# A change to a kernel

A Trainium2 kernel in raw Bass. Each change is traced through the code before it is run; then its result is given, and at the end why.

## The inputs

From the reference program:

~~~python
kernel_name = 'mk_gnn_preln_d4_gnn_r32_9dce5c'
~~~

The reference program's inputs, by name, type and shape:

~~~text
x: float32 [3125, 256]
src: int32 [53125]
dst: int32 [53125]
edge_type_8: int32 [53125]
edge_weight: float32 [53125]
L0_gnn_weight: float32 [256, 256]
L1_gnn_weight: float32 [8, 8192]
L2_gnn_Wq: float32 [256, 256]
L2_gnn_Wk: float32 [256, 256]
L2_gnn_Wv: float32 [256, 256]
L2_gnn_Wo_w: float32 [256, 256]
L2_gnn_Wo_b: float32 [256]
L2_gnn_ln1_g: float32 [256]
L2_gnn_ln1_b: float32 [256]
L2_gnn_ln2_g: float32 [256]
L2_gnn_ln2_b: float32 [256]
L2_gnn_ffn_w1: float32 [256, 512]
L2_gnn_ffn_b1: float32 [512]
L2_gnn_ffn_w2: float32 [512, 256]
L2_gnn_ffn_b2: float32 [256]
L3_gnn_W: float32 [8, 256, 32]
L3_gnn_a: float32 [8, 64]
~~~

## The kernel

This version passes the check below. Parts that the changes do not touch are left out, as marked.

~~~python
from contextlib import ExitStack
import concourse.bass as bass
from concourse import mybir
from concourse.alu_op_type import AluOpType as ALU
ACT = mybir.ActivationFunctionType
AX = mybir.AxisListType
F32 = mybir.dt.float32
I32 = mybir.dt.int32
BF16 = mybir.dt.bfloat16
P = 128
N = 3125
D = 256
# ... lines 13 to 16 left out
NT = N // NP
NTP = NT + 1
EC = -(-E // P)
ET = (E + NT * (P - 1)) // P + 1
G = 5
NG = 4
ITER = ET // (G * NG)
# ... lines 24 to 31 left out
T = G * NG
MW = D + H
assert ET == ITER * G * NG and N == NT * NP
class Link:
    def __init__(self, eng, sem):
        self.eng, self.sem, self.n = eng, sem, 0
    def __call__(self, ins):
        self.n += 1
        ins.then_inc(self.sem, 1)
        self.eng.wait_ge(self.sem, self.n)
def build(nc, x, src, dst, edge_type_8, edge_weight, L0_gnn_weight, L1_gnn_weight, L2_gnn_Wq, L2_gnn_Wk,
# ... lines 43 to 51 left out
    rel_table = dram("rel_table", [NTP * NP * H, D])
    key_table = dram("key_table", [NTP * NP, D])
    value_table = dram("value_table", [NTP * NP, D])
    wh_table = dram("wh_table", [NTP * NP, D])
    s1_table = dram("s1_table", [NTP * NP, H])
    score_rows = dram("score_rows", [SQ * H, P])
    prob_rows = dram("prob_rows", [SQ * H, P])
    with top:
        def sb(ctx, name, shape, dt=F32):
            return ctx.enter_context(nc.sbuf_tensor(name, shape, dt))
# ... lines 62 to 74 left out
        X = sb(top, "X", [NP, NTP, D])
        acc = sb(top, "acc", [NP, NTP, MW])
        table = sb(top, "table", [NP, NTP, D])
        ident = sb(top, "ident", [P, P])
        iota_f = sb(top, "iota_f", [P, P])
        iota_p = sb(top, "iota_p", [P, 1])
        ones = sb(top, "ones", [P, P])
        own_s = sb(top, "own_s", [1, ET], I32)
        own_d = sb(top, "own_d", [1, ET], I32)
        meta = sb(top, "meta", [P, ET, 4])
        rel_idx = sb(top, "rel_idx", [P, ET], I32)
        src_idx = sb(top, "src_idx", [P, ET], I32)
        slot_idx = sb(top, "slot_idx", [P, ET], I32)
        ldst = sb(top, "ldst", [P, ET])
        lsrc = sb(top, "lsrc", [P, ET])
        rstd = sb(top, "rstd", [NP, NTP])
        nmr = sb(top, "nmr", [NP, NTP])
        def constants_and_edges():
            with ExitStack() as c:
                srcn, dstn, typn = (sb(c, n, [P, EC], I32) for n in ("srcn", "dstn", "typn"))
# ... lines 95 to 100 left out
                before = sb(c, "before", [P, P])
# ... lines 102 to 116 left out
                offs = sb(c, "offs", [1, ET], I32)
# ... lines 118 to 120 left out
                (s_set, s_in, s_const, s_ch, s_pe, s_cnt, s_end, s_rows, s_seq, s_x, s_ld, s_off, s_ready, s_tr, s_trc,
                 s_fill, s_ld2) = (sem(c, "e_" + n) for n in
                            "set in const ch pe cnt end rows seq x ld off ready tr trc fill ld2".split())
                q = ET // 4
                tiles = edges.rearrange("e (o f) -> e o f", o=1)
                def load_rows(eng, half, done):
                    with eng.Fori(0, ET // 8) as i:
                        js = [i * 8 + (half * 4 + k) for k in range(4)]
                        at = [eng.value_load(offs[0:1, bass.ds(j, 1)], min_val=0, max_val=E) for j in js]
                        for j, off in zip(js, at):
                            eng.dma_start(meta[:, bass.ds(j, 1), :], tiles[bass.ds(off, P), :, :]).then_inc(done, 16)
                with nc.Block() as block:
# ... lines 133 to 138 left out
                    def _(pool):
# ... lines 140 to 142 left out
                        k(g.iota(iota_f[:, :], [[1, P]], base=0, channel_multiplier=0, **exact))
# ... lines 144 to 147 left out
                        k(g.affine_select(out=before[:, :], in_=ones[:, :], pattern=[[1, P]], compare_op=ALU.is_gt,
                                          fill=0.0, base=0, channel_multiplier=-1))
                        k(g.affine_select(out=upto[:, :], in_=ones[:, :], pattern=[[1, P]], compare_op=ALU.is_ge,
                                          fill=0.0, base=0, channel_multiplier=-1))
                        k(g.affine_select(out=ident[:, :], in_=ident[:, :], pattern=[[1, P]], compare_op=ALU.not_equal,
                                          fill=1.0, base=0, channel_multiplier=-1))
                    @block.sync
                    def _(sp):
# ... lines 156 to 167 left out
                        with sp.Fori(0, ITER) as i:
# ... lines 169 to 183 left out
                        sp.wait_ge(s_seq, 16 * (3 + ITER + 8))
# ... lines 185 to 207 left out
                    def _(dve):
# ... lines 209 to 239 left out
                        with dve.Fori(0, NT) as b:
                            at = b * 6 + n0
                            tile = iota_f[:, bass.ds(b, 1)]
# ... lines 243 to 277 left out
                        with dve.Fori(0, NT) as b:
                            v.tensor_scalar(tmp[:, :], bins[:, :], iota_f[:, bass.ds(b, 1)], first[:, bass.ds(b, 1)],
# ... lines 280 to 318 left out
        def moments(of, tag):
            with ExitStack() as c:
                st = sb(c, tag + "st", [NP, NTP, 6])
                s_st, s_sq, s_ch = (sem(c, tag + n) for n in ("s_st", "s_sq", "s_ch"))
                with nc.Block() as block:
                    @block.vector
                    def _(dve):
                        v = nc.vector
                        with dve.Fori(0, NTP) as t:
                            v.bn_stats(st[:, bass.ds(t, 1), :].rearrange("p t f -> p (t f)"),
                                       of[:, bass.ds(t, 1), 0:D].rearrange("p t f -> p (t f)")).then_inc(s_st, 1)
                        dve.wait_ge(s_st, NTP)
# ... lines 331 to 346 left out
        def project(tag, w, width, units, put, store=None, copies=2, stores=1, rows=None):
            with ExitStack() as c:
# ... lines 349 to 351 left out
                pT = [ps(c, f"{tag}pT{s}", [P, 2, 256]) for s in range(2)]
                pO = [ps(c, f"{tag}pO{s}", [P, banks * 512]) for s in range(2)]
                s_h, s_t, s_c, s_o, s_e, s_d = ([sem(c, f"{tag}{n}{s}") for s in range(2)]
                                                for n in ("s_h", "s_t", "s_c", "s_o", "s_e", "s_d"))
                U, C = units, copies
# ... lines 357 to 366 stand in the diff
                                else:
                                    nc.scalar.activation(h[:, s, :], rows[:, bass.ds(t, 1), 0:D].rearrange("p t f -> p (t f)"),
                                                         ACT.Copy).then_inc(s_h[s], 1)
# ... lines 370 to 393 stand in the diff
                                        for k, rhs in parts:
                                            ins = nc.tensor.matmul(pO[z][0:NP, n0:n1], hT[:, s, k, :], rhs,
                                                                   start=k == parts[0][0], stop=k == parts[-1][0])
# ... lines 397 to 418 stand in the diff
            with ExitStack() as c:
                wt = sb(c, "w0", [P, 2, D])
                load_all([(wt[:, :, :], L0_gnn_weight.rearrange("(k p) n -> p k n", p=P))], "w0")
                moments(X, "a0")
# ... lines 423 to 429 stand in the diff
        def layer1_in():
            with ExitStack() as c:
                wt = sb(c, "w1", [P, 2, H, P])
                ry = sb(c, "ry", [NP, 2, H, 2, P])
                s_z = sem(c, "w1z")
# ... lines 435 to 440 left out
                load_all([(wt[(b % 4) * DH:(b % 4 + 1) * DH, b // 4, :, (b % 4) * DH:(b % 4 + 1) * DH], blocks[b])
                          for b in range(H)], "w1")
                moments(X, "a1")
                def w(u, n0, n1):
                    return [(u, wt[:, u, n0 // P:n1 // P, :])]
# ... lines 446 to 453 stand in the diff
                            nc.scalar.activation(o, i, ACT.Copy).then_inc(s_e[u], 1)
                        else:
                            nc.vector.tensor_copy(o, i).then_inc(s_e[u], 1)
# ... lines 457 to 463 stand in the diff
        def layer2_in():
            with ExitStack() as c:
                wt = sb(c, "w2", [P, 2, 3 * D])
                kv = sb(c, "kv", [NP, 2, 2 * D])
                load_all([(wt[:, :, i * D:(i + 1) * D], a.rearrange("(k p) n -> p k n", p=P))
                          for i, a in enumerate((L2_gnn_Wk, L2_gnn_Wv, L2_gnn_Wq))], "w2")
# ... lines 470 to 485 stand in the diff
                project("d2", whole(wt), 3 * D, 1, put, store, stores=2)
        def layer3_in():
            with ExitStack() as c:
                wt = sb(c, "w3", [P, 2, D + 2 * H])
                av = sb(c, "av", [P, H, 2 * DH])
# ... lines 491 to 501 left out
                            for i in range(2):
                                go(nc.vector.tensor_tensor(wa[:, :, :], wt[:, k, 0:D].rearrange("p (h d) -> p h d", h=H),
                                                           av[:, :, i * DH:(i + 1) * DH], ALU.mult))
                                go(nc.vector.tensor_reduce(wt[:, k, D + i * H:D + (i + 1) * H], wa[:, :, :], AX.X, ALU.add))
                moments(X, "a3")
# ... lines 507 to 520 stand in the diff
                project("d3", whole(wt), D + 2 * H, 1, put, store, stores=2)
        def load_all(pairs, tag):
            with ExitStack() as c:
                s_l = sem(c, tag + "ld")
                with nc.Block() as block:
# ... lines 526 to 530 left out
        def add_sums(tag):
            with ExitStack() as c:
                s_a = sem(c, tag + "a")
                with nc.Block() as block:
                    @block.vector
                    def _(dve):
                        nc.vector.tensor_tensor(X[:, 0:NT, :], X[:, 0:NT, :], acc[:, 0:NT, 0:D], ALU.add).then_inc(s_a, 1)
                        dve.wait_ge(s_a, 1)
                        nc.vector.memset(acc[:, :, :], 0.0).then_inc(s_a, 1)
        regs = {e.engine: [e.alloc_register(f"own_{k}_{i}") for i in range(G)]
                for k, e in (("pe", nc.tensor), ("dve", nc.vector))}
        def owners(eng, own, it, q, hi):
            eng.reg_load(regs[eng.engine], own[0:1, bass.ds(it * T + q * G, G)])
            return [eng.snap(r, min_val=0, max_val=hi) for r in regs[eng.engine]]
        def scatter_by_source():
            with ExitStack() as c:
                bl = sb(c, "bl", [NP, NG, G * P])
                oht = sb(c, "oht", [NP, NG, G * P])
# ... lines 549 to 554 stand in the diff
                    sem(c, "sc_" + n) for n in "oht_made idx_made expanded messaged s_d".split())
                with nc.Block() as block:
                    @block.sync
                    def _(sp):
                        with sp.Fori(0, ITER) as it:
# ... lines 560 to 564 left out
                    def _(dve):
                        v = nc.vector
                        dve.sem_inc(oht_made, NG)
                        with dve.Fori(0, ITER) as it:
                            for q in range(NG):
                                dve.wait_ge(bl_in[q], it * 16 + 16)
# ... lines 571 to 577 stand in the diff
                    @block.tensor
                    def _(pe):
                        pe.sem_inc(expanded, T)
                        with pe.Fori(0, ITER) as it:
                            for q in range(NG):
                                own = owners(pe, own_d, it, q, NT)
                                pe.wait_ge(oht_made, it * NG + (NG + q + 1))
                                for i in range(G):
                                    n = q * G + i
                                    pe.wait_ge(messaged, it * T + (T + n - 1))
                                    nc.tensor.matmul(pE[n % 2][:, 0:D], oht[:, q, i * P:(i + 1) * P],
                                                     table[:, bass.ds(own[i], 1), :], start=True, stop=True
                                                     ).then_inc(expanded, 1)
                    @block.scalar
                    def _(act):
# ... lines 593 to 599 stand in the diff
                                    nc.scalar.activation(msg[:, q, i, 0:D], pE[n % 2][:, 0:D], ACT.Copy,
                                                         scale=meta[:, bass.ds(it * T + n, 1), 2]).then_inc(messaged, 1)
                    @block.gpsimd
                    def _(pool):
# ... lines 604 to 609 stand in the diff
                                pool.wait_ge(messaged, it * T + (T + (q + 1) * G))
                                pool.wait_ge(s_d, it * NG + (q + 2))
                                nc.gpsimd.tensor_tensor(dummy[:, :], dummy[:, :], dummy[:, :], ALU.add).then_inc(s_d, 1)
                                for i in range(G):
                                    nc.gpsimd.indirect_dma_start(
# ... lines 615 to 621 stand in the diff
                msg = sb(c, tag + "msg", [P, NG, G, MW])
                oh = sb(c, tag + "oh", [P, T, NP])
                idx = sb(c, tag + "idx", [P, NG, G], I32)
                prows = sb(c, tag + "prows", [10 * H, 2, P])
                pcols = sb(c, tag + "pcols", [P, T, H])
                dummy = sb(c, tag + "dummy", [1, 1], I32)
                pM = [ps(c, f"{tag}pM{i}", [P, 512]) for i in range(G)]
                pT = [ps(c, f"{tag}pT{i}", [P, 512]) for i in range(2)]
                filled = [sem(c, f"{tag}filled{q}") for q in range(NG)]
                p_in = [sem(c, f"{tag}p_in{k}") for k in range(2)]
                idx_made, oh_made, summed, added, turned, copied, prepared, s_d = (
                    sem(c, tag + n) for n in "idx_made oh_made summed added turned copied prepared s_d".split())
                table_of, index = gather or (None, None)
                fill = 16 * (G if gather else 1)
                with nc.Block() as block:
                    @block.sync
                    def _(sp):
                        if probs or not gather:
# ... lines 640 to 646 stand in the diff
                                    for q in range(NG):
                                        sp.wait_ge(summed, it * T + (q + 1) * G)
                                        sp.dma_start(msg[:, q, :, :], by_src[bass.ds((it * T + q * G) * P, G * P), :]
                                                     .rearrange("(t p) f -> p t f", p=P)).then_inc(filled[q], 16)
                    @block.gpsimd
                    def _(pool):
                        if gather:
                            nc.gpsimd.memset(dummy[:, :], 0).then_inc(s_d, 1)
                            with pool.Fori(0, ITER) as it:
                                for q in range(NG):
                                    pool.wait_ge(idx_made, it * NG + (q + 1))
                                    pool.wait_ge(summed, it * T + (q + 1) * G)
                                    pool.wait_ge(s_d, it * NG + (q + 1))
                                    nc.gpsimd.tensor_tensor(dummy[:, :], dummy[:, :], dummy[:, :], ALU.add).then_inc(s_d, 1)
                                    for i in range(G):
                                        nc.gpsimd.indirect_dma_start(
                                            msg[:, q, i, 0:D], None, table_of,
# ... lines 664 to 687 stand in the diff
                                                        ).then_inc(turned, 1)
                            for q in range(NG):
                                pe.wait_ge(filled[q], it * fill + fill)
                                pe.wait_ge(oh_made, it * NG + (q + 1))
                                for i in range(G):
                                    n = q * G + i
                                    pe.wait_ge(added, it * T + (n + 1))
                                    nc.tensor.matmul(pM[i][0:NP, 0:width], oh[:, n, :], msg[:, q, i, 0:width],
                                                     start=True, stop=True).then_inc(summed, 1)
                    @block.vector
                    def _(dve):
                        v = nc.vector
                        def add(it, q):
                            node_tile = owners(dve, own, it, q, NT)
                            for i in range(G):
                                n = q * G + i
                                dve.wait_ge(summed, it * T + (T + n + 1))
                                dve.wait_ge(added, it * T + (n + G))
# ... lines 706 to 717 stand in the diff
                                    v.tensor_copy(msg[:, q, :, D:MW], pq).then_inc(prepared, 1)
                                    place = ldst[:, at].unsqueeze(2)
                                elif gather:
                                    place = ldst[:, at].unsqueeze(2)
                                else:
                                    dve.wait_ge(filled[q], it * fill + fill)
                                    place = msg[:, q, :, D:D + 1]
                                o = oh[:, q * G:(q + 1) * G, :]
                                if weighted:
                                    for i in range(G):
                                        j = bass.ds(it * T + (q * G + i), 1)
                                        ins = v.tensor_scalar(oh[:, q * G + i, :], iota_f[:, 0:NP], ldst[:, j], meta[:, j, 2],
                                                              ALU.is_equal, ALU.mult)
                                else:
                                    ins = v.tensor_tensor(o, iota_f[:, 0:NP].unsqueeze(1).to_broadcast([P, G, NP]),
# ... lines 733 to 737 left out
        def scores(tag, table_of, width):
            dots = width == D
            with ExitStack() as c:
# ... lines 741 to 744 left out
                idx = sb(c, tag + "idx", [P, NG, G], I32)
                sc = sb(c, tag + "sc", [P, T, H])
                srow = sb(c, tag + "srow", [10 * H, 2, P])
                dummy = sb(c, tag + "dummy", [1, 1], I32)
                pE = [ps(c, f"{tag}pE{s}", [P, 512]) for s in range(4)]
                pT = [ps(c, f"{tag}pT{s}", [P, 512]) for s in range(2)]
                bl_in, gathered = ([sem(c, f"{tag}{n}{q}") for q in range(NG)] for n in ("bl_in", "gathered"))
                stored = [sem(c, f"{tag}stored{k}") for k in range(2)]
                oht_made, idx_made, expanded, scored, multiplied, turned, copied, s_d = (
                    sem(c, tag + n) for n in "oht_made idx_made expanded scored multiplied turned copied s_d".split())
                with nc.Block() as block:
                    @block.sync
                    def _(sp):
                        with sp.Fori(0, ITER) as it:
# ... lines 759 to 763 left out
                    def _(pool):
                        nc.gpsimd.memset(dummy[:, :], 0).then_inc(s_d, 1)
                        with pool.Fori(0, ITER) as it:
                            for q in range(NG):
                                pool.wait_ge(idx_made, it * NG + (q + 1))
                                pool.wait_ge(multiplied, it * T + (q + 1) * G)
                                pool.wait_ge(s_d, it * NG + (q + 1))
                                nc.gpsimd.tensor_tensor(dummy[:, :], dummy[:, :], dummy[:, :], ALU.add).then_inc(s_d, 1)
                                for i in range(G):
                                    nc.gpsimd.indirect_dma_start(
                                        rows[:, q, i, :], None, table_of,
# ... lines 775 to 787 stand in the diff
                            for q in range(NG):
                                own = owners(pe, own_d, it, q, NT)
                                pe.wait_ge(oht_made, it * NG + (NG + q + 1))
                                for i in range(G):
                                    n = q * G + i
                                    pe.wait_ge(multiplied, it * T + (T + n - 3))
                                    nc.tensor.matmul(pE[n % 4][:, 0:width], oht[:, q, i * P:(i + 1) * P],
                                                     table[:, bass.ds(own[i], 1), 0:width], start=True, stop=True
                                                     ).then_inc(expanded, 1)
                                if q == 2:
                                    turn(it, 0)
# ... lines 799 to 823 stand in the diff
                                            AX.X, ALU.add).then_inc(scored, 1)
                        with dve.Fori(0, ITER) as it:
                            for q in range(NG):
                                dve.wait_ge(bl_in[q], it * 16 + 16)
                                dve.wait_ge(expanded, it * T + (q + 1) * G)
                                v.tensor_scalar(oht[:, q, :], bl[:, q, :], iota_p[0:NP, :], None,
# ... lines 830 to 844 stand in the diff
                                            head_sums(it, n - 1)
                                    else:
                                        v.tensor_tensor(sc[:, n, :], rows[:, q, i, :], pE[n % 4][:, 0:width],
                                                        ALU.add).then_inc(multiplied, 1)
                            if dots:
                                head_sums(it, T - 1)
        def softmax(tag, floor_zero, slope, scale):
            with ExitStack() as c:
# ... lines 853 to 860 left out
                s_in, s_pe, s_ch, s_e, s_p, s_out = (sem(c, tag + n) for n in "s_in s_pe s_ch s_e s_p s_out".split())
                by_head = score_rows.rearrange("(c t h) p -> h c t p", c=CH, t=CT, h=H)
                to_head = prob_rows.rearrange("(c t h) p -> h c t p", c=CH, t=CT, h=H)
                with nc.Block() as block:
# ... lines 865 to 878 left out
                    def _(pe):
                        for d in range(2):
                            pe.wait_ge(s_e, 2 * d + 1)
# ... lines 882 to 884 left out
                            pe.wait_ge(s_e, 2 * d + 2)
                            nc.tensor.transpose(pC[:, d:d + 1], row[:, 3, :], ident[0:1, 0:1]).then_inc(s_pe, 1)
                    @block.vector
                    def _(dve):
# ... lines 889 to 896 left out
                        for d in range(2):
# ... lines 898 to 904 left out
                            v.tensor_reduce(ends[:, 2 * d + 1:2 * d + 2], mask[:, :], AX.X, ALU.min).then_inc(s_e, 1)
# ... lines 906 to 916 left out
                            v.memset(row[:, 0, :], 0.0).then_inc(s_e, 1)
# ... lines 918 to 925 left out
                        v.tensor_tensor(s[:, :], s[:, :], m[:, :], ALU.subtract).then_inc(s_e, 1)
                    @block.scalar
                    def _(act):
                        act.wait_ge(s_e, 5)
                        nc.scalar.activation(s[:, :], s[:, :], ACT.Exp).then_inc(s_p, 1)
        def divide(tag, add, least):
            with ExitStack() as c:
                s_ch = sem(c, tag + "ch")
                with nc.Block() as block:
                    @block.vector
                    def _(dve):
# ... lines 937 to 940 left out
                        for h in range(H):
                            a = acc[:, :, h * DH:(h + 1) * DH]
                            v.tensor_tensor(a, a, acc[:, :, D + h:D + h + 1].to_broadcast([NP, NTP, DH]), ALU.mult).then_inc(s_ch, 1)
                        dve.wait_ge(s_ch, 2 + H)
        def normalise(tag, to, of, func, gain=None, shift=None):
            with ExitStack() as c:
                s_n, s_ch = sem(c, tag + "n"), sem(c, tag + "ch")
                with nc.Block() as block:
                    @block.scalar
                    def _(act):
                        with act.Fori(0, NTP) as t:
# ... lines 952 to 954 left out
                    if gain is not None:
                        @block.vector
                        def _(dve):
                            go = Link(dve, s_ch)
                            dve.wait_ge(s_n, NTP)
                            wide = [NP, NTP, D]
                            go(nc.vector.tensor_tensor(to[:, :, :], to[:, :, :], gain[0:NP, :].unsqueeze(1).to_broadcast(wide), ALU.mult))
                            go(nc.vector.tensor_tensor(to[:, :, :], to[:, :, :], shift[0:NP, :].unsqueeze(1).to_broadcast(wide), ALU.add))
        def add_row(tag, to, row):
            with ExitStack() as c:
                s_ch = sem(c, tag + "ch")
                with nc.Block() as block:
                    @block.vector
                    def _(dve):
                        nc.vector.tensor_tensor(to[:, :, :], to[:, :, :], row[0:NP, :].unsqueeze(1).to_broadcast([NP, NTP, D]),
                                                ALU.add).then_inc(s_ch, 1)
                        dve.wait_ge(s_ch, 1)
        def feed_forward(w1, w2, b1):
            F = 4
            with ExitStack() as c:
                uT = sb(c, "uT", [P, 2, 2, NP])
                gT = sb(c, "gT", [P, 2, F, NP])
                u = sb(c, "u", [NP, 2, D])
                pT = [ps(c, f"ffT{s}", [P, 2, 256]) for s in range(2)]
                pH = [ps(c, f"ffH{s}", [P, F, P]) for s in range(2)]
                pO = [ps(c, f"ffO{s}", [P, 512]) for s in range(2)]
                s_u, s_t, s_c, s_h, s_g, s_o, s_a = ([sem(c, f"ff_{n}{s}") for s in range(2)]
                                                     for n in "u t c h g o a".split())
# ... lines 983 to 1031 stand in the diff
            with ExitStack() as c:
                wo = sb(c, "wo", [P, 2, D])
                vecs = sb(c, "vecs", [P, 6, D])
                w1 = sb(c, "w1f", [P, 2, 2 * D])
                w2 = sb(c, "w2f", [P, 4, D])
                b1 = sb(c, "b1f", [P, 4])
# ... lines 1038 to 1041 left out
                         + [(vecs[:, i, :], a.partition_broadcast(P)) for i, a in enumerate(
                             (L2_gnn_Wo_b, L2_gnn_ln1_g, L2_gnn_ln1_b, L2_gnn_ffn_b2, L2_gnn_ln2_g, L2_gnn_ln2_b))], "fw")
                divide("dv2", 1e-8, 0.0)
                normalise("n2", table, X, ACT.Relu)
                add_row("bo", table, vecs[:, 0, :])
# ... lines 1047 to 1053 stand in the diff
                moments(table, "m1")
                normalise("n3", table, table, ACT.Identity, vecs[:, 1, :], vecs[:, 2, :])
                feed_forward(w1, w2, b1)
                add_row("b2", table, vecs[:, 3, :])
                moments(table, "m2")
                normalise("n4", table, table, ACT.Identity, vecs[:, 4, :], vecs[:, 5, :])
                s_a = sem(c, "resid")
                with nc.Block() as block:
                    @block.vector
                    def _(dve):
                        nc.vector.tensor_tensor(X[:, :, :], X[:, :, :], table[:, :, :], ALU.add).then_inc(s_a, 1)
                        nc.vector.memset(acc[:, :, :], 0.0).then_inc(s_a, 1)
        def write_out():
            with ExitStack() as c:
                s_o = sem(c, "written")
                with nc.Block() as block:
                    @block.sync
                    def _(sp):
                        sp.dma_start(out.rearrange("(t p) f -> p t f", p=NP), X[:, 0:NT, :]).then_inc(s_o, 16)
                        sp.wait_ge(s_o, 16)
# ... lines 1074 to 1102 left out
~~~

## The check

Each version is built for the chip and then run in the instruction-level simulator with its race detector on. The run must end, and the outputs must be finite and agree with the reference within bounds. A version can fail by a data race, a semaphore race, a deadlock, NaN or inf, wrong values, a read of memory that it has not written, or a refusal by the build. The simulator fills memory that was never written with NaN and refuses most reads of bytes that still belong to an earlier tile. The race detector takes semaphore waits and drains, with what follows from them, as order. Queue order serves between TensorE's matmuls and transposes, except in the row-tile case below; on another engine it does not order a compute instruction's write after an earlier compute instruction's read, whatever the distance. It also counts as data races, when nothing orders them, two engines on one PSUM bank and 32-partition quadrant, reads included; two matmuls from different row tiles of one tiling mode into one bank and quadrant; and two Pool instructions in which different Q7 cores both read or both write the same 16 partitions, the cores being counted from each operand's start partition. A wait on an engine's compute instruction covers its earlier compute instructions. Most reads of SBUF or PSUM bytes last written under another tensor's name are refused, padding included.

## Change 1, to the kernel above

~~~diff
--- before.py
+++ after.py
@@ -357,10 +357,12 @@
                 with nc.Block() as block:
                     @block.scalar
                     def _(act):
+                        for s in range(2):
+                            act.sem_inc(s_e[s], 1)
                         with act.Fori(0, NTP // 2) as it:
                             for s in range(2):
                                 t = it * 2 + s
-                                act.wait_ge(s_t[s], it)
+                                act.wait_ge(s_t[s], it + 1)
                                 if rows is None:
                                     nc.scalar.activation(h[:, s, :], X[:, bass.ds(t, 1), :].rearrange("p t f -> p (t f)"), ACT.Relu,
                                                          bias=nmr[:, bass.ds(t, 1)], scale=rstd[:, bass.ds(t, 1)]).then_inc(s_h[s], 1)
@@ -370,24 +372,27 @@
                             put("act", act, it, pO, s_o, s_e, s_d)
                     @block.tensor
                     def _(pe):
+                        for s in range(2):
+                            pe.sem_inc(s_t[s], 1)
+                            pe.sem_inc(s_o[s], 1)
                         with pe.Fori(0, NTP // 2) as it:
                             for s in range(2):
                                 pe.wait_ge(s_h[s], it + 1)
-                                pe.wait_ge(s_c[s], it)
+                                pe.wait_ge(s_c[s], it + 1)
                                 for k in range(2):
                                     ins = nc.tensor.transpose(pT[s][:, k, 0:NP], h[:, s, k * P:(k + 1) * P], ident[0:NP, 0:NP])
                                 ins.then_inc(s_t[s], 1)
                             for s in range(2):
-                                pe.wait_ge(s_c[s], it + 1)
+                                pe.wait_ge(s_c[s], it + 2)
                                 for u in range(U):
                                     z = (s * U + u) % 2
                                     if U == 2:
                                         if s == 0:
-                                            pe.wait_ge(s_e[z], it * 2)
+                                            pe.wait_ge(s_e[z], it * 2 + 1)
                                         else:
-                                            pe.wait_ge(s_e[z], it * 2 + 1)
+                                            pe.wait_ge(s_e[z], it * 2 + 2)
                                     else:
-                                        pe.wait_ge(s_e[z], it * C)
+                                        pe.wait_ge(s_e[z], it * C + 1)
                                     for n0 in range(0, width, 512):
                                         n1 = min(width, n0 + 512)
                                         parts = w(u, n0, n1)
@@ -397,22 +402,26 @@
                                     ins.then_inc(s_o[z], 1)
                     @block.vector
                     def _(dve):
+                        for s in range(2):
+                            dve.sem_inc(s_c[s], 1)
                         with dve.Fori(0, NTP // 2) as it:
                             for s in range(2):
-                                dve.wait_ge(s_t[s], it + 1)
+                                dve.wait_ge(s_t[s], it + 2)
                                 if U == 2:
-                                    dve.wait_ge(s_o[1], it * 2)
+                                    dve.wait_ge(s_o[1], it * 2 + 1)
                                 else:
-                                    dve.wait_ge(s_o[s], it)
+                                    dve.wait_ge(s_o[s], it + 1)
                                 nc.vector.tensor_copy(hT[:, s, :, :], pT[s][:, :, 0:NP]).then_inc(s_c[s], 1)
                             put("dve", dve, it, pO, s_o, s_e, s_d)
                     if store is not None:
                         @block.sync
                         def _(sp):
+                            for s in range(2):
+                                sp.sem_inc(s_d[s], 1)
                             with sp.Fori(0, NTP // 2) as it:
                                 store(sp, it, s_e, s_d)
                             for s in range(2):
-                                sp.wait_ge(s_d[s], stores * 16 * (NTP // 2))
+                                sp.wait_ge(s_d[s], stores * 16 * (NTP // 2) + 1)
         def whole(wt):
             return lambda u, n0, n1: [(k, wt[:, k, n0:n1]) for k in range(2)]
         def layer0_in():
@@ -423,7 +432,7 @@
                 def put(who, eng, it, pO, s_o, s_e, s_d):
                     if who == "act":
                         for s in range(2):
-                            eng.wait_ge(s_o[s], it + 1)
+                            eng.wait_ge(s_o[s], it + 2)
                             nc.scalar.activation(table[:, bass.ds(it * 2 + s, 1), :].rearrange("p t f -> p (t f)"),
                                                  pO[s][0:NP, 0:D], ACT.Copy).then_inc(s_e[s], 1)
                 project("d0", whole(wt), D, 1, put, copies=1)
@@ -446,8 +455,8 @@
                 def put(who, eng, it, pO, s_o, s_e, s_d):
                     u = 0 if who == "act" else 1
                     for s in range(2):
-                        eng.wait_ge(s_o[u], it * 2 + (s + 1))
-                        eng.wait_ge(s_d[s], it * 16)
+                        eng.wait_ge(s_o[u], it * 2 + (s + 2))
+                        eng.wait_ge(s_d[s], it * 16 + 1)
                         o = ry[:, s, :, u, :]
                         i = pO[u][0:NP, :].rearrange("p (r f) -> p r f", r=H)
                         if u == 0:
@@ -457,7 +466,7 @@
                 def store(sp, it, s_e, s_d):
                     for s in range(2):
                         for u in range(2):
-                            sp.wait_ge(s_e[u], it * 2 + (s + 1))
+                            sp.wait_ge(s_e[u], it * 2 + (s + 2))
                         sp.dma_start(rel_table[bass.ds((it * 2 + s) * (NP * H), NP * H), :].rearrange("(p r) f -> p (r f)", r=H),
                                      ry[:, s, :, :, :].rearrange("p r k f -> p (r k f)")).then_inc(s_d[s], 16)
                 project("d1", w, H * P, 2, put, store)
@@ -470,16 +479,16 @@
                 moments(X, "a2")
                 def put(who, eng, it, pO, s_o, s_e, s_d):
                     for s in range(2):
-                        eng.wait_ge(s_o[s], it + 1)
+                        eng.wait_ge(s_o[s], it + 2)
                         if who == "act":
-                            eng.wait_ge(s_d[s], it * 32)
+                            eng.wait_ge(s_d[s], it * 32 + 1)
                             nc.scalar.activation(kv[:, s, :], pO[s][0:NP, 0:2 * D], ACT.Copy).then_inc(s_e[s], 1)
                         else:
                             nc.vector.tensor_copy(table[:, bass.ds(it * 2 + s, 1), :].rearrange("p t f -> p (t f)"),
                                                   pO[s][0:NP, 2 * D:3 * D]).then_inc(s_e[s], 1)
                 def store(sp, it, s_e, s_d):
                     for s in range(2):
-                        sp.wait_ge(s_e[s], it * 2 + 2)
+                        sp.wait_ge(s_e[s], it * 2 + 3)
                         rows = bass.ds((it * 2 + s) * NP, NP)
                         sp.dma_start(key_table[rows, :], kv[:, s, 0:D]).then_inc(s_d[s], 16)
                         sp.dma_start(value_table[rows, :], kv[:, s, D:2 * D]).then_inc(s_d[s], 16)
@@ -507,14 +516,14 @@
                 def put(who, eng, it, pO, s_o, s_e, s_d):
                     if who == "act":
                         for s in range(2):
-                            eng.wait_ge(s_o[s], it + 1)
-                            eng.wait_ge(s_d[s], it * 32)
+                            eng.wait_ge(s_o[s], it + 2)
+                            eng.wait_ge(s_d[s], it * 32 + 1)
                             nc.scalar.activation(wh[:, s, :], pO[s][0:NP, 0:MW], ACT.Copy).then_inc(s_e[s], 1)
                             nc.scalar.activation(table[:, bass.ds(it * 2 + s, 1), 0:H].rearrange("p t f -> p (t f)"),
                                                  pO[s][0:NP, MW:MW + H], ACT.Copy).then_inc(s_e[s], 1)
                 def store(sp, it, s_e, s_d):
                     for s in range(2):
-                        sp.wait_ge(s_e[s], it * 2 + 2)
+                        sp.wait_ge(s_e[s], it * 2 + 3)
                         rows = bass.ds((it * 2 + s) * NP, NP)
                         sp.dma_start(wh_table[rows, :], wh[:, s, 0:D]).then_inc(s_d[s], 16)
                         sp.dma_start(s1_table[rows, :], wh[:, s, D:MW]).then_inc(s_d[s], 16)
@@ -549,6 +558,7 @@
                 msg = sb(c, "msg", [P, NG, G, MW])
                 idx = sb(c, "idx", [P, NG, G], I32)
                 dummy = sb(c, "sc_dummy", [1, 1], I32)
+                counted = sb(c, "sc_counted", [1, NG], I32)
                 pE = [ps(c, f"pE{s}", [P, 512]) for s in range(2)]
                 bl_in, scattered = ([sem(c, f"sc_{n}{q}") for q in range(NG)] for n in ("bl_in", "scattered"))
                 oht_made, idx_made, expanded, messaged, s_d = (
@@ -571,7 +581,7 @@
                                 dve.wait_ge(expanded, it * T + (q + 1) * G)
                                 v.tensor_scalar(oht[:, q, :], bl[:, q, :], iota_p[0:NP, :], None,
                                                 ALU.is_equal).then_inc(oht_made, 1)
-                                dve.wait_ge(scattered[q], it * (16 * G))
+                                dve.wait_ge(scattered[q], it * (16 * G) + 16)
                                 j = bass.ds((it * NG + q) * G, G)
                                 v.tensor_copy(msg[:, q, :, D:D + 1], lsrc[:, j].unsqueeze(2)).then_inc(idx_made, 1)
                                 v.tensor_copy(idx[:, q, :], slot_idx[:, j]).then_inc(idx_made, 1)
@@ -593,7 +603,7 @@
                         act.sem_inc(messaged, T)
                         with act.Fori(0, ITER) as it:
                             for q in range(NG):
-                                act.wait_ge(scattered[q], it * (16 * G))
+                                act.wait_ge(scattered[q], it * (16 * G) + 16)
                                 for i in range(G):
                                     n = q * G + i
                                     act.wait_ge(expanded, it * T + (T + n + 1))
@@ -604,6 +614,8 @@
                         nc.gpsimd.memset(dummy[:, :], 0).then_inc(s_d, 1)
                         nc.gpsimd.memset(msg[:, :, :, D + 1:MW], 0.0).then_inc(s_d, 1)
                         pool.wait_ge(s_d, 2)
+                        for q in range(NG):
+                            nc.gpsimd.dma_start(counted[:, q:q + 1], dummy[:, :]).then_inc(scattered[q], 16)
                         with pool.Fori(0, ITER) as it:
                             for q in range(NG):
                                 pool.wait_ge(idx_made, it * (2 * NG) + 2 * (q + 1))
@@ -615,7 +627,7 @@
                                         by_src, bass.IndirectOffsetOnAxis(ap=idx[:, q, i:i + 1], axis=0), msg[:, q, i, :], None,
                                         bounds_check=ET * P - 1, oob_is_err=False).then_inc(scattered[q], 16)
                         for q in range(NG):
-                            pool.wait_ge(scattered[q], ITER * 16 * G)
+                            pool.wait_ge(scattered[q], ITER * 16 * G + 16)
         def sum_over_edges(tag, own, gather=None, weighted=False, probs=False):
             width = MW if probs else D
             with ExitStack() as c:
@@ -640,7 +652,7 @@
                             with sp.Fori(0, ITER) as it:
                                 if probs:
                                     for k in range(2):
-                                        sp.wait_ge(turned, it * 2)
+                                        sp.wait_ge(turned, it * 2 + 1)
                                         sp.dma_start(prows[:, k, :], prob_rows[bass.ds((it * T + k * 10) * H, 10 * H), :]
                                                      ).then_inc(p_in[k], 16)
                                 if not gather:
@@ -664,24 +676,26 @@
                                             bass.IndirectOffsetOnAxis(ap=idx[:, q, i:i + 1], axis=0)).then_inc(filled[q], 16)
                     @block.scalar
                     def _(act):
+                        act.sem_inc(copied, 1)
                         if gather:
                             with act.Fori(0, ITER) as it:
                                 for q in range(NG):
-                                    act.wait_ge(filled[q], it * fill)
+                                    act.wait_ge(summed, it * T + (q + 1) * G)
                                     nc.scalar.activation(idx[:, q, :], index[:, bass.ds((it * NG + q) * G, G)],
                                                          ACT.Copy).then_inc(idx_made, 1)
                                 if probs:
                                     for k in range(2):
-                                        act.wait_ge(turned, it * 2 + (k + 1))
-                                        act.wait_ge(prepared, it * NG)
+                                        act.wait_ge(turned, it * 2 + (k + 2))
+                                        act.wait_ge(prepared, it * NG + 1)
                                         nc.scalar.activation(pcols[:, k * 10:(k + 1) * 10, :].rearrange("p t h -> p (t h)"),
                                                              pT[k][:, 0:10 * H], ACT.Copy).then_inc(copied, 1)
                     @block.tensor
                     def _(pe):
+                        pe.sem_inc(turned, 1)
                         pe.sem_inc(summed, T)
                         with pe.Fori(0, ITER) as it:
                             if probs:
-                                pe.wait_ge(copied, it * 2)
+                                pe.wait_ge(copied, it * 2 + 1)
                                 for k in range(2):
                                     pe.wait_ge(p_in[k], it * 16 + 16)
                                     nc.tensor.transpose(pT[k][:, 0:10 * H], prows[:, k, :], ident[0:10 * H, 0:10 * H]
@@ -706,12 +720,13 @@
                                 at = acc[:, bass.ds(node_tile[i], 1), 0:width]
                                 v.tensor_tensor(at, at, pM[i][0:NP, 0:width].unsqueeze(1), ALU.add).then_inc(added, 1)
                         dve.sem_inc(added, G)
+                        dve.sem_inc(prepared, 1)
                         with dve.Fori(0, ITER) as it:
                             for q in range(NG):
                                 at = bass.ds((it * NG + q) * G, G)
                                 if probs:
                                     dve.wait_ge(filled[q], it * fill + fill)
-                                    dve.wait_ge(copied, it * 2 + (q // 2 + 1))
+                                    dve.wait_ge(copied, it * 2 + (q // 2 + 2))
                                     m = msg[:, q, :, 0:D].rearrange("p g (h d) -> p g h d", h=H)
                                     pq = pcols[:, q * G:(q + 1) * G, :]
                                     v.tensor_tensor(m, m, pq.unsqueeze(3).to_broadcast([P, G, H, DH]), ALU.mult)
@@ -775,13 +790,14 @@
                                         bass.IndirectOffsetOnAxis(ap=idx[:, q, i:i + 1], axis=0)).then_inc(gathered[q], 16)
                     @block.tensor
                     def _(pe):
+                        pe.sem_inc(turned, 1)
                         pe.sem_inc(expanded, T)
                         def turn(it, k):
                             if dots:
-                                pe.wait_ge(scored, it * T + (k + 1) * 10)
+                                pe.wait_ge(scored, it * T + (k * 10 + 11))
                             else:
                                 pe.wait_ge(multiplied, it * T + (T + (k + 1) * 10))
-                            pe.wait_ge(copied, it * 2 + k)
+                            pe.wait_ge(copied, it * 2 + (k + 1))
                             nc.tensor.transpose(pT[k][0:10 * H, 0:P], sc[:, k * 10:(k + 1) * 10, :].rearrange("p t h -> p (t h)"),
                                                 ident[:, :]).then_inc(turned, 1)
                         with pe.Fori(0, ITER) as it:
@@ -799,25 +815,29 @@
                             turn(it, 1)
                     @block.scalar
                     def _(act):
+                        act.sem_inc(copied, 1)
+                        for k in range(2):
+                            act.sem_inc(stored[k], 1)
                         with act.Fori(0, ITER) as it:
                             for q in range(NG):
-                                act.wait_ge(gathered[q], it * (16 * G))
+                                act.wait_ge(multiplied, it * T + (q + 1) * G)
                                 nc.scalar.activation(idx[:, q, :], src_idx[:, bass.ds((it * NG + q) * G, G)],
                                                      ACT.Copy).then_inc(idx_made, 1)
                             for k in range(2):
-                                act.wait_ge(turned, it * 2 + (k + 1))
-                                act.wait_ge(stored[k], it * 16)
+                                act.wait_ge(turned, it * 2 + (k + 2))
+                                act.wait_ge(stored[k], it * 16 + 1)
                                 nc.scalar.activation(srow[:, k, :], pT[k][0:10 * H, 0:P], ACT.Copy).then_inc(copied, 1)
-                                act.wait_ge(copied, it * 2 + (k + 1))
+                                act.wait_ge(copied, it * 2 + (k + 2))
                                 act.dma_start(score_rows[bass.ds((it * T + k * 10) * H, 10 * H), :], srow[:, k, :]
                                               ).then_inc(stored[k], 16)
                         for k in range(2):
-                            act.wait_ge(stored[k], ITER * 16)
+                            act.wait_ge(stored[k], ITER * 16 + 1)
                     @block.vector
                     def _(dve):
                         v = nc.vector
                         dve.sem_inc(oht_made, NG)
                         dve.sem_inc(multiplied, T)
+                        dve.sem_inc(scored, 1)
                         def head_sums(it, n):
                             dve.wait_ge(multiplied, it * T + (T + n + 1))
                             v.tensor_reduce(sc[:, n, :], prod[:, n % 2, :].rearrange("p (h d) -> p h d", h=H),
@@ -830,15 +850,15 @@
                                                 ALU.is_equal).then_inc(oht_made, 1)
                                 dve.wait_ge(gathered[q], it * (16 * G) + 16 * G)
                                 if q == 0:
-                                    dve.wait_ge(turned, it * 2)
+                                    dve.wait_ge(turned, it * 2 + 1)
                                 for i in range(G):
                                     n = q * G + i
                                     dve.wait_ge(expanded, it * T + (T + n + 1))
                                     if dots:
                                         if n:
-                                            dve.wait_ge(scored, it * T + (n - 1))
+                                            dve.wait_ge(scored, it * T + n)
                                         else:
-                                            dve.wait_ge(scored, it * T)
+                                            dve.wait_ge(scored, it * T + 1)
                                         v.tensor_tensor(prod[:, n % 2, :], rows[:, q, i, :], pE[n % 4][:, 0:width],
                                                         ALU.mult).then_inc(multiplied, 1)
                                         if n:
@@ -983,49 +1003,57 @@
                 with nc.Block() as block:
                     @block.tensor
                     def _(pe):
+                        for s in range(2):
+                            for counted in (s_t[s], s_h[s], s_o[s]):
+                                pe.sem_inc(counted, 1)
                         with pe.Fori(0, NTP // 2) as it:
                             for s in range(2):
                                 pe.wait_ge(s_u[s], it + 1)
-                                pe.wait_ge(s_c[s], it)
+                                pe.wait_ge(s_c[s], it + 1)
                                 for k in range(2):
                                     ins = nc.tensor.transpose(pT[s][:, k, 0:NP], u[:, s, k * P:(k + 1) * P], ident[0:NP, 0:NP])
                                 ins.then_inc(s_t[s], 1)
                             for s in range(2):
-                                pe.wait_ge(s_c[s], it + 1)
-                                pe.wait_ge(s_g[s], it * F)
+                                pe.wait_ge(s_c[s], it + 2)
+                                pe.wait_ge(s_g[s], it * F + 1)
                                 for f in range(F):
                                     for k in range(2):
                                         ins = nc.tensor.matmul(pH[s][:, f, 0:NP], w1[:, k, f * P:(f + 1) * P], uT[:, s, k, :],
                                                                start=k == 0, stop=k == 1)
                                 ins.then_inc(s_h[s], 1)
                             for s in range(2):
-                                pe.wait_ge(s_g[s], it * F + F)
-                                pe.wait_ge(s_a[s], it)
+                                pe.wait_ge(s_g[s], it * F + (F + 1))
+                                pe.wait_ge(s_a[s], it + 1)
                                 for f in range(F):
                                     ins = nc.tensor.matmul(pO[s][0:NP, 0:D], gT[:, s, f, :], w2[:, f, :], start=f == 0, stop=f == F - 1)
                                 ins.then_inc(s_o[s], 1)
                     @block.scalar
                     def _(act):
+                        for s in range(2):
+                            act.sem_inc(s_g[s], 1)
                         with act.Fori(0, NTP // 2) as it:
                             for s in range(2):
-                                act.wait_ge(s_t[s], it)
+                                act.wait_ge(s_t[s], it + 1)
                                 nc.scalar.activation(u[:, s, :], table[:, bass.ds(it * 2 + s, 1), :].rearrange("p t f -> p (t f)"),
                                                      ACT.Copy).then_inc(s_u[s], 1)
                             for s in range(2):
-                                act.wait_ge(s_h[s], it + 1)
-                                act.wait_ge(s_o[s], it)
+                                act.wait_ge(s_h[s], it + 2)
+                                act.wait_ge(s_o[s], it + 1)
                                 for f in range(F):
                                     nc.scalar.activation(gT[:, s, f, :], pH[s][:, f, 0:NP], ACT.Gelu,
                                                          bias=b1[:, f:f + 1]).then_inc(s_g[s], 1)
                     @block.vector
                     def _(dve):
+                        for s in range(2):
+                            dve.sem_inc(s_c[s], 1)
+                            dve.sem_inc(s_a[s], 1)
                         with dve.Fori(0, NTP // 2) as it:
                             for s in range(2):
-                                dve.wait_ge(s_t[s], it + 1)
-                                dve.wait_ge(s_h[s], it)
+                                dve.wait_ge(s_t[s], it + 2)
+                                dve.wait_ge(s_h[s], it + 1)
                                 nc.vector.tensor_copy(uT[:, s, :, :], pT[s][:, :, 0:NP]).then_inc(s_c[s], 1)
                             for s in range(2):
-                                dve.wait_ge(s_o[s], it + 1)
+                                dve.wait_ge(s_o[s], it + 2)
                                 at = table[:, bass.ds(it * 2 + s, 1), :]
                                 nc.vector.tensor_tensor(at, at, pO[s][0:NP, 0:D].unsqueeze(1), ALU.add).then_inc(s_a[s], 1)
         def transformer_rest():
@@ -1047,7 +1075,7 @@
                 def put(who, eng, it, pO, s_o, s_e, s_d):
                     if who == "dve":
                         for s in range(2):
-                            eng.wait_ge(s_o[s], it + 1)
+                            eng.wait_ge(s_o[s], it + 2)
                             at = table[:, bass.ds(it * 2 + s, 1), :]
                             nc.vector.tensor_tensor(at, at, pO[s][0:NP, 0:D].unsqueeze(1), ALU.add).then_inc(s_e[s], 1)
                 project("dO", whole(wo), D, 1, put, copies=1, rows=acc)
~~~

### Trace

1. The diff, hunk by hunk.
 - `project`: act primes `s_e`, pe primes `s_t` and `s_o`, dve primes `s_c`, sp primes `s_d`, each by 1. All waits on them rise by 1.
 - `put`/`store` of layers 0, 1, 2, 3 and of `dO`: waits rise by 1.
 - `scatter_by_source`: new SBUF tensor `counted` [1, NG] I32. Four Pool DMAs from `dummy` into it, each adding 16 to `scattered[q]`. Three waits rise by 16.
 - `sum_over_edges`: `copied`, `turned`, `prepared` primed by 1. The act wait on `filled[q]` becomes a wait on `summed`.
 - `scores`: `turned`, `copied`, `stored`, `scored` primed by 1. The act wait on `gathered[q]` becomes one on `multiplied`.
 - `feed_forward`: seven semaphore families, all but `s_u` primed by 1.

2. `project`, `s_t`/`s_c`/`s_h`. Trip 0: act waits `s_t[0]` >= 1, met by pe's priming. pe waits `s_c[0]` >= 1, met by dve's. The transpose takes `s_t[0]` to 2, and dve waits `it + 2` = 2. The copy takes `s_c[0]` to 2, and pe's second wait is 2. Trip 1: act needs 2, the transpose of trip 0. A last trip `it` needs `it + 1`, the same shift. Each count of `s_t` and `s_c` equals the old one plus a priming that stands before its own engine's loop.

3. `s_e` is primed by act, yet in `dO` only dve raises it and in `d1` dve raises `s_e[1]`. Could pe's first `s_e[z]` >= 1 be met by dve instead? dve's increment follows `eng.wait_ge(s_o[s], it + 2)`, so it follows pe's matmul, which follows that wait. Act's priming alone can meet it. In `d2` act and dve each add 1 per trip, so trip 1 needs 3 = 1 + 2, and `store` needs `it * 2 + 3` = 3 on trip 0. `d1`, u = 0: s = 0 needs 2 and s = 1 needs 3, with pe raising `s_o[0]` from 1 to 2 to 3. For s = 0, z = u, so pe wants `it * 2 + 1`, then `it * 2 + 2`, both one above the old values.

4. `s_d`: sp adds 1, then DMAs add 16. Trip 0 put waits for 1; trip 1 in `d1` waits for 17, in `d2` for 33, all copies landed. Could partial DMA increments meet 17 early? In `d1` one DMA per slot per trip gives 1 + 16 only when complete; in `d2` both must finish. The arithmetic holds, and sp's priming precedes its DMAs. The Trainium skill on DMA says a DMA's semaphore must be 0 at its first use and be awaited in multiples of 16; this priming breaks that advice on the SP queue, and `stored` does the same on the ACT queue. Whether the build or simulator enforces it is not printed; it stays a smaller risk.

5. `scatter_by_source`, the counts. `scattered[q]` gets 16 from the priming DMA. dve and act wait `it * (16 * G) + 16`: 16 on trip 0, 96 on trip 1, that is 16 + 5 x 16. The first indirect DMA on slot q follows `idx_made`, hence dve's wait for 16, so it cannot supply that 16. The final wait is `ITER * 16 * G + 16`. No deadlock: the priming waits only on `pool.wait_ge(s_d, 2)`, met by the two memsets.

6. `scatter_by_source`, the bytes. Each of the four DMAs `nc.gpsimd.dma_start(counted[:, q:q + 1], dummy[:, :])` reads `dummy`. The memset of `dummy` is waited for, so the bytes are written. `counted` has 16 bytes, four disjoint cells, and nothing reads it. The reads of `dummy` are the question: who next writes it? The loop has `nc.gpsimd.tensor_tensor(dummy[:, :], dummy[:, :], dummy[:, :], ALU.add)`.

7. By hand, it = 0, q = 0, Pool waits before that write:
 - `idx_made` >= 2: dve's two copies for q = 0, after `dve.wait_ge(scattered[0], 16)`. This proves the DMA into `counted[0]` done.
 - `messaged` >= 20 + 5: act's five activations of q = 0, after `act.wait_ge(scattered[0], 16)`. Same DMA again.
 - `s_d` >= 2: the memsets.
 Nothing among these waits on `scattered[1]`, `[2]` or `[3]`. dve reaches `scattered[1]` only in its q = 1 pass, after the `idx_made` values that Pool needed. pe's waits are on `oht_made` and `messaged`, and sp's printed part names no such wait.

8. Does something else order the other three DMAs' reads before the write? All four go out on the Pool queue ahead of the `tensor_tensor`. The Trainium skill states that DMAs run on the 16 engines, finish independently, and that only the full count on a completion semaphore shows completion; completion of the first says nothing of the later ones. Each has its own semaphore. Issue by Pool is not completion of the read. So the DMAs for q = 1, 2, 3 read the 4 bytes of `dummy` while the q = 0 add writes the same 4 bytes, with no order. That the value stays 0 does not matter to the race rule. For q = 1 the add is ordered after `counted[1]`, but again not after q = 2 and 3.

9. `sum_over_edges`: act now waits `summed` >= `it * T + (q + 1) * G` before rewriting `idx`. Trip 0: 5 against pe's 20 primed. Trip 1: 25, the five q = 0 matmuls of trip 0, each behind `pe.wait_ge(filled[q], ...)`, so the gathers that read `idx` have landed. `turned`: pe raises it to 2 and 3, act waits `k + 2`; `copied` likewise, with dve at 2 and 3. `prepared` at trip 1 needs 5 = 4 + 1. All close.

10. `scores`: `multiplied` >= 25 on trip 1 means five multiplies, each behind dve's `gathered` wait, so `idx` is free. `scored` for n = 2 needs 2, meaning one sum done, which frees `prod` slot 0; n = 0 at trip 1 needs 21. `turn(it, 0)` needs 11, ten sums. `stored` needs 17 on trip 1. These close.

11. `feed_forward`: trip 0 needs `s_h` 2, `s_g` 5, `s_o` 2, `s_c` 2, `s_a` 1; increments give 1 + 1, 1 + 4, 1 + 1, 1 + 1, 1. Trip 1 needs `s_g` 5 before rewriting `pH`. These close.

12. Weighing. The shifted counts agree throughout. The unordered pair in `scatter_by_source`, the priming DMAs of q = 1 to 3 reading `dummy` against Pool's first add, exists on every schedule as a lack of order. The SP/ACT priming of DMA semaphores is a lesser doubt of refusal or semaphore race. The forecast is a data race on `dummy`.

Verdict before the run: it fails with a data race (chance of passing: 13 in 100).

### Result

The version failed with a data race.

~~~text
RaceCondition: Single-core race (core 0)
WRITE(sc_dummy) without proper synchronization with prior op READ(sc_dummy) that updates sc_scattered1 to 16, but this WRITE only waited on sc_scattered1 >= 0 since its last clear or decrement (15 increments before that are not counted). The prior op is SDMA packets on SWDGE queue 0 (qPoolDynamic) engines 0 (#1 on engine 0).
Prior Instruction I-1594 :  PL DMACopy out=[dt.int32@sc_counted_set+1:[[4, 1], [1, 1]]] in=[dt.int32@sc_dummy_set:[[1, 1], [1, 1]]] queue=qPoolDynamic mode=Copy oob_is_err=True cce_op=AluOpType.bypass single_packet=False ant_dge_precooked=False  update:S[sc_scattered1]+=16
Current Instruction I-1617 :  PL TensorTensor wait:S[sc_s_d]>=R[Pool_tmp_1614] out=[dt.int32@sc_dummy_set:[[1, 1], [1, 1]]] in=[dt.int32@sc_dummy_set:[[1, 1], [1, 1]], dt.int32@sc_dummy_set:[[1, 1], [1, 1]]] op=AluOpType.add  update:S[sc_s_d]++1
~~~

## Trying a fix

Steps 6 to 8 found this: I-1594 is the q = 1 priming DMA reading `sc_dummy`, and I-1617 the loop's add, which has waited on `sc_scattered1` >= 0 only. Pool must wait for all four counts of 16 before `pool.Fori`. No other printed `dummy` feeds a DMA.

~~~diff
--- before.py
+++ after.py
@@ -617,4 +617,6 @@
                         for q in range(NG):
                             nc.gpsimd.dma_start(counted[:, q:q + 1], dummy[:, :]).then_inc(scattered[q], 16)
+                        for q in range(NG):
+                            pool.wait_ge(scattered[q], 16)
                         with pool.Fori(0, ITER) as it:
                             for q in range(NG):
~~~

Each new wait needs all 16 increments of its own priming DMA, and the indirect DMAs on the same semaphore are issued only later. Every read of `dummy` therefore precedes the first add. The priming DMAs depend only on the memsets, so no deadlock arises, and no count shifts. The remaining risk is a fault hidden behind this one, chiefly the engine priming of the DMA semaphores `s_d` and `stored`; their arithmetic closes. Chance of passing: 84 in 100.

The patched version passed the check.

The run confirms that four waits of 16 before `pool.Fori` order the priming reads before the add; the patched version was not run on a chip. It cures the race and keeps the whole change, but Pool's first add and first indirect DMAs now also wait for the priming DMAs of q = 1, 2 and 3. "Pool must wait for all four counts" is too strong: step 7 shows that the first add already followed the q = 0 DMA, and a written source that Pool's loop does not write would also serve.

## Why change 1 failed

The deciding rule: issuing a DMA does not order its read before a later write by the issuing engine, and, as the Trainium skill on DMA has it, a count short of the full one on its semaphore does not show completion. Before the change no DMA read `dummy`, and Pool's own accesses to it were ordered by `s_d`.

Only the checker objects: `dummy` is memset to 0, the add writes 0 over 0, and no printed line reads `counted`. Not run on a chip.

The trace in hindsight. The forecast was right. Steps 7 and 8 decided it: the waits before the q = 0 add were shown to reach only `scattered[0]`, and the message names q = 1. Both steps hold.

Step 7 covered only the printed part of the sync queue and said so; the message's `sc_scattered1 >= 0` settles that gap. Step 4's lesser doubt, priming `s_d` and `stored` to 1 before DMAs add 16, stands unchanged in the patched version. The check accepts it; for the chip it remains not run, against the Trainium skill's advice that a DMA semaphore be 0 at first use.

To carry over. When a DMA is added, if only to advance a semaphore, treat its source as still being read until a wait that proves that DMA complete (one for its full count, say) or a drain that covers it has passed, directly or through a chain of other waits, and check each later write to that source, even one that rewrites the same value on the issuing engine.
